# A change to a kernel

A Trainium2 kernel in raw Bass. Each change is traced through the code before it is run; then its result is given, and at the end why.

## The inputs

From the reference program:

~~~python
kernel_name = 'mk_adaln_d1_jaxref_r8_c0910b'
_drawn_inputs = setup_inputs
def setup_inputs(seed: int=0):
    np.random.seed(seed)
    _w = jnp.asarray
    def _L0_attn_setup():
        import jax, jax.numpy as jnp
        import numpy as np
        NUM_HEADS = 16
        BASE = 10000.0
        def _rope(t, cos_t, sin_t):
            k_max = t.shape[-1] // 2
            tr = t.reshape(*t.shape[:-1], k_max, 2)
            x0, x1 = (tr[..., 0], tr[..., 1])
            out = jnp.stack([cos_t * x0 - sin_t * x1, sin_t * x0 + cos_t * x1], axis=-1)
            return out.reshape(t.shape)
        key = jax.random.key(seed)
        ks = jax.random.split(key, 5)
        b, n, c = (4, 512, 128)
        return {'x': jax.random.normal(ks[0], (b, n, c), jnp.float32), 'W_qk': jax.random.normal(ks[1], (2 * c, c), jnp.float32) * 0.02, 'b_qk': jax.random.normal(ks[2], (2 * c,), jnp.float32) * 0.02, 'lepe_w': jax.random.normal(ks[3], (c, 1, 3), jnp.float32) * 0.1, 'lepe_b': jax.random.normal(ks[4], (c,), jnp.float32) * 0.02}
    _L0_attn_in = _L0_attn_setup()
    def _L0_ffn_setup():
        import jax, jax.numpy as jnp
        import numpy as np
        B, N, DIM = (2, 256, 128)
        HEADS, DIM_HEAD, EXPERTS = (8, 64, 8)
        SCALE = DIM_HEAD ** (-0.5)
        key = jax.random.key(seed)
        ks = jax.random.split(key, 6)
        dim_inner = HEADS * DIM_HEAD
        return {'x': jax.random.normal(ks[0], (B, N, DIM), jnp.float32), 'w_q': jax.random.normal(ks[1], (DIM, dim_inner), jnp.float32) * 0.02, 'w_k': jax.random.normal(ks[2], (DIM, dim_inner), jnp.float32) * 0.02, 'w_gate': jax.random.normal(ks[3], (DIM, HEADS * EXPERTS), jnp.float32) * 0.02, 'value_experts': jax.random.normal(ks[4], (EXPERTS, HEADS, DIM, DIM_HEAD), jnp.float32) * 0.02, 'output_experts': jax.random.normal(ks[5], (EXPERTS, HEADS, DIM_HEAD, DIM), jnp.float32) * 0.02}
    _L0_ffn_in = _L0_ffn_setup()
    _L0_c = _w((lambda *s: np.random.randn(*s).astype(np.float32) * 0.05)(4, 128))
    _L0_wmod = _w((lambda *s: np.random.randn(*s).astype(np.float32) * 0.05)(128, 6 * 128) * 128 ** (-0.5))
    _d = {'L0_attn_x': _L0_attn_in['x'], 'L0_attn_W_qk': _L0_attn_in['W_qk'], 'L0_attn_b_qk': _L0_attn_in['b_qk'], 'L0_attn_lepe_w': _L0_attn_in['lepe_w'], 'L0_attn_lepe_b': _L0_attn_in['lepe_b'], 'L0_ffn_w_q': _L0_ffn_in['w_q'], 'L0_ffn_w_k': _L0_ffn_in['w_k'], 'L0_ffn_w_gate': _L0_ffn_in['w_gate'], 'L0_ffn_value_experts': _L0_ffn_in['value_experts'], 'L0_ffn_output_experts': _L0_ffn_in['output_experts'], 'L0_c': _L0_c, 'L0_wmod': _L0_wmod}
    _x0 = _d['L0_attn_x']
    _d['L0_attn_x'] = jax.random.normal(jax.random.fold_in(jax.random.key(seed), 1), (4, 1024, 128), dtype=_x0.dtype)
    del _x0
    return _d
def setup_inputs(seed=0):
    import zlib
    import numpy as np
    out = dict(_drawn_inputs(seed))
    spreads = {}
    factors = {'L0_attn_W_qk': 8.0,
     'L0_attn_b_qk': 24.395,
     'L0_attn_lepe_b': 8.0,
     'L0_ffn_w_q': 8.0,
     'L0_ffn_w_k': 8.0,
     'L0_ffn_w_gate': 8.0,
     'L0_ffn_value_experts': 8.0,
     'L0_ffn_output_experts': 8.0}
    for name, (base, spread) in spreads.items():
        noise = np.random.default_rng([zlib.crc32(name.encode()), seed]).standard_normal(out[name].shape)
        drawn = base * np.exp(spread * noise) if base else spread * noise
        out[name] = jnp.asarray(drawn.astype(out[name].dtype))
    for name, factor in factors.items():
        out[name] = (out[name] * factor).astype(out[name].dtype)
    return out
~~~

## The kernel

This version passes the check below. Parts that the changes do not touch are left out, as marked.

~~~python
from contextlib import ExitStack
import numpy as np
import concourse.bass as bass
from concourse import mybir
B, N, C = 4, 1024, 128
T = N // 128
LH = 16
LD = C // LH
H, K, E = 8, 64, 8
HP = H // 2
EC = E * K // 128
SCALE = float(K) ** -0.5
EPS = 1e-5
MASKED = -1e30
SATURATED = 17.0
MOD_SA, MOD_CA, MOD_GA, MOD_SB, MOD_CB, MOD_GB = range(6)
CONSTS = {"ident": C, "rot": C, "rot_t": C, "same_head": C, "head_of": LH, "rank": E, "expert_of": EC,
          "causal": 128, "causal_t": 128, "row_of": H * 128}
KEPT = 7
CONST_AT = {n: sum(list(CONSTS.values())[:i]) for i, n in enumerate(CONSTS)}
MAX_ORDER = [4, 0, 5, 1, 6, 2, 7, 3]
KEY_ORDER = [0, 4, 1, 5, 2, 6, 3, 7]
HEAD_ORDER = [(what, n) for what, ns in (
# ... lines 24 to 28 left out
PROJECTED = [2, 3, 5, 7, 8, 8, 8, 8, 8]
VALUES_MAX = {(t, e): (h, n) for h, at in enumerate(
    (((4, 0), (4, 2), (4, 4), (4, 6), (5, 0), (5, 2), (5, 4), (5, 6)),
     ((6, 1), (6, 3), (6, 5), (6, 7), (7, 1), (7, 2), (7, 4), (7, 5)))) for n, (t, e) in enumerate(at)}
VALUES_ROW = {(6, 0): 0, (7, 7): 1}
P_AT = [128 * (T * j - j * (j - 1) // 2) for j in range(T + 1)]
SMALL_LOADS = 10
DVE_STEPS = 48
def adaln_block(nc, x, w_qk_t, b_q, b_k, lepe_w, lepe_b, w_q, w_k, w_gate, v_exp, o_exp, c_t, w_mod, consts, out):
    f32, bf16, u32, f32r = mybir.dt.float32, mybir.dt.bfloat16, mybir.dt.uint32, mybir.dt.float32r
    ALU, ACT, AX = mybir.AluOpType, mybir.ActivationFunctionType, mybir.AxisListType
    ctx = ExitStack()
    with ctx:
        def sb(name, shape, dt=f32):
            return ctx.enter_context(nc.sbuf_tensor(name, shape, dt))
        per_batch = {}
        def sem(name, per=0):
            made = ctx.enter_context(nc.semaphore(name))
            per_batch[id(made)] = per
            return made
        def own(h):
            return slice(K * (h % 2), K * (h % 2) + K)
        def other(h):
            return own(h + 1)
        def tiles(ap, w=C):
            return ap.rearrange("p (t c) -> p t c", c=w)
        small_loaded = sem("small_loaded")
        proj_loaded = sem("proj_loaded")
        silu_exp_ready = sem("silu_exp_ready")
        silu_ready = sem("silu_ready")
        mod_ps_ready = sem("mod_ps_ready")
        setup_ready = sem("setup_ready")
        wait_carried = sem("wait_carried")
        x_loaded = sem("x_loaded", 16)
        mod_picked = sem("mod_picked", 1)
        var_ready = sem("var_ready", 2)
        rstd_ready = sem("rstd_ready", 2)
        xn_ready = sem("xn_ready", 2 * T)
        xnT_ps = sem("xnT_ps", 2)
        hT_ready = sem("hT_ready", 1)
        h2T_ready = sem("h2T_ready", 1)
        hn_ps = sem("hn_ps", 1)
        hn_ready = sem("hn_ready", 1)
        q_ps = sem("q_ps", 1)
        k_ps = sem("k_ps", 1)
        qneg_ready = sem("qneg_ready", 1)
        kneg_ready = sem("kneg_ready", 1)
        qexp_ready = sem("qexp_ready", 1)
        kexp_ready = sem("kexp_ready", 1)
        qT_ready = sem("qT_ready", 1)
        k_ready = sem("k_ready", 1)
# ... lines 80 to 88 left out
        att_ps = sem("att_ps", 1)
# ... lines 90 to 95 left out
        logit_ps = sem("logit_ps", 1)
# ... lines 97 to 102 left out
        val_ps = sem("val_ps", T * E)
# ... lines 104 to 133 left out
        dve_step = sem("dve_step", DVE_STEPS)
# ... lines 135 to 137 left out
        def const(name, rows=128):
            at, tensor = CONST_AT[name], cst
            if at >= kept:
                at, tensor = at - kept, cst_once
            return tensor[0:rows, at:at + CONSTS[name]]
        ident = const("ident")
        wqk_sb = sb("wqk_sb", [C, 2 * C])
        bq_sb, bk_sb = sb("bq_sb", [C, 1]), sb("bk_sb", [1, C])
        bq1_sb, bqm_sb = sb("bq1_sb", [C, 1]), sb("bqm_sb", [C, 1])
        lw_sb, lb_sb = sb("lw_sb", [C, 3]), sb("lb_sb", [C, 1])
        wq_sb, wk_sb = sb("wq_sb", [C, H * K]), sb("wk_sb", [C, H * K])
        wg_sb = sb("wg_sb", [C, H * E])
        v_w = sb("v_w", [C, E, H * K])
        o_w = sb("o_w", [128, H * EC, C])
        cT_sb, sig_sb, silu_sb = sb("cT_sb", [C, B]), sb("sig_sb", [C, B]), sb("silu_sb", [C, B])
        mod_sb = sb("mod_sb", [C, 6, B])
        ga_row = sb("ga_row", [128, B, C])
        ident_b = sb("ident_b", [128, 128], bf16)
        causal_b, causal_tb = sb("causal_b", [128, 128], bf16), sb("causal_tb", [128, 128], bf16)
        row_of_b = sb("row_of_b", [H, H * 128], bf16)
        ones_sb = sb("ones_sb", [1, 128])
        half_sb = sb("half_sb", [128, T])
        x_sb, x1_sb = sb("x_sb", [128, T, C]), sb("x1_sb", [128, T, C])
        modb, gb_sb = sb("modb", [C, 6]), sb("gb_sb", [C, 1])
        stats, mv, ve = sb("stats", [128, T, 6]), sb("mv", [128, T, 2]), sb("ve", [128, T])
        rstd = sb("rstd", [128, T])
        p_sb = sb("p_sb", [128, 2, P_AT[T]])
        spare = p_sb[:, :, :].rearrange("p a n -> p (a n)")
        xn, att, x1_next = (tiles(spare[:, i * N:(i + 1) * N]) for i in range(3))
        conv, ke, qe, qT, kn = (spare[:, i * N:(i + 1) * N] for i in range(3, 8))
        lg, eq, mask = (spare[:, 4 * N + i * N // 2:4 * N + (i + 1) * N // 2].rearrange("p (t e) -> p t e", e=E)
                        for i in range(3))
        hT = sb("hT", [C, N + 2])
        h2T = sb("h2T", [C, N])
        selT = h2T[0:H, 0:N // 2].bitcast(bf16)
        v_sb = sb("v_sb", [128, T, H, K + 1])
        v_flat = v_sb[:, :, :, :].rearrange("p t h k -> p (t h k)")
        hn = v_flat[:, 0:T * (C + 1)].rearrange("p (t c) -> p t c", c=C + 1)
        yT, out_sb = v_flat[:, 2 * N:3 * N], tiles(v_flat[:, 3 * N:4 * N])
        o_sb = sb("o_sb", [128, T, H, K])
        qk = sb("qk", [128, 2, HP, N])
        q_hl, k_hh = sb("q_hl", [128, 3, N], f32r), sb("k_hh", [128, 3, N], f32r)
        q_hm, k_l1 = sb("q_hm", [128, 2, N], f32r), sb("k_l1", [128, 2, N], f32r)
        spread_all = qk[:, :, :, :].rearrange("p a h n -> p (a h) n")
        z, oT = spread_all[:, 0:4], spread_all[:, 4:8]
        wmod_sb, sign_sb = spread_all[:, 7, 0:6 * C], spread_all[:, 6, 0:B * C]
        cst_once = spread_all[:, 0:2, :].rearrange("p h n -> p (h n)")[:, 0:sum(CONSTS.values()) - kept]
        def wmod_view(m):
            return wmod_sb[:, m * C:(m + 1) * C]
        kv_sb, rkv_sb = sb("kv_sb", [C, C]), sb("rkv_sb", [C, C])
        kvz = sb("kvz", [C, C + LH])
        ksum = sb("ksum", [C, 1])
        den = sb("den", [128, T * LH])
        top, best, sel = sb("top", [128, T * H]), sb("best", [128, T * H]), sb("sel", [128, T * H])
        gate = sb("gate", [128, T * H])
        m8, mrow = sb("m8", [128, 2, T]), sb("mrow", [T, 2, 128], f32r)
        rden = sb("rden", [128, 2, 4])
        PS = ctx.enter_context(nc.psum_tensor("PS", [128, 8 * 512], f32))
        def bank(i, n=1):
            return PS[:, i * 512:(i + n) * 512]
        def max_slot(h, t):
            return bank(4 if h < 2 else 1, 2) if t >= 4 else bank(6 if h < 2 else 0)
        block = ctx.enter_context(nc.Block())
        class Counts:
            def __init__(self, eng, first=0):
                self.eng, self.held, self.start = eng, None, {}
                self.ahead = 0
                self.target = eng.alloc_register(f"{eng.engine.name}_target")
                for per in sorted({p for p in per_batch.values() if p}):
                    self.start[per] = eng.alloc_register(f"{eng.engine.name}_start_{per}")
                    eng.reg_mov(self.start[per], first * per)
            def __call__(self, sem, count):
                per = per_batch[id(sem)]
                count += any(sem is s for s in one_ahead.values()) + self.ahead * per
                assert count > 0
                if self.held != (per, count):
                    self.eng.reg_add(self.target, self.start[per], count)
                    self.held = (per, count)
                return self.target
            def next_batch(self):
                self.held = None
                for per, register in self.start.items():
                    self.eng.reg_add(register, register, per)
        @block.sync
        def _(sp):
            x_v = x.rearrange("b (t p) c -> b p t c", p=128)
            out_v = out.rearrange("b (t p) c -> b p t c", p=128)
            sp.dma_start(x_sb[:], x_v[0, :, :, :]).then_inc(x_loaded, 16)
            small = ((cT_sb[:], c_t), (wmod_sb, w_mod), (cst[:], consts[:, 0:kept]), (cst_once, consts[:, kept:]),
                     (wqk_sb[:], w_qk_t), (bq_sb[:], b_q), (bk_sb[:], b_k), (lw_sb[:], lepe_w), (lb_sb[:], lepe_b),
                     (wg_sb[:], w_gate))
            assert len(small) == SMALL_LOADS
            for dst, src in small:
                sp.dma_start(dst, src).then_inc(small_loaded, 16)
            for dst, src in ((wq_sb[:], w_q), (wk_sb[:], w_k), (v_w[:], v_exp), (o_w[:], o_exp)):
                sp.dma_start(dst, src).then_inc(proj_loaded, 16)
            upto = Counts(sp)
            sp.wait_ge(x1_ready, upto(x1_ready, 1))
            sp.dma_start(x_sb[:], x_v[1, :, :, :]).then_inc(x_loaded, 16)
            def batch(b, load_next):
                for h in range(H):
                    sp.wait_ge(maxrow_ready, upto(maxrow_ready, h + 1))
                    sp.dma_start(q_hm[other(h).start:other(h).start + 1, h % 2, :].bitcast(f32),
                                 mrow[:, h % 2, :].bitcast(f32)).then_inc(maxrow_in, 16)
                if load_next:
                    sp.wait_ge(x1_ready, upto(x1_ready, 2))
                    sp.dma_start(x_sb[:], x_v[b + 2, :, :, :]).then_inc(x_loaded, 16)
                sp.wait_ge(out_ready, upto(out_ready, 1))
                sp.dma_start(out_v[b, :, :, :], out_sb[:]).then_inc(out_stored, 16)
                upto.next_batch()
            with sp.Fori(0, B - 2) as b:
                batch(b, True)
            batch(B - 2, False)
            batch(B - 1, False)
            sp.wait_ge(out_stored, 16 * B + 1)
        @block.gpsimd
        def _(pool):
            upto = Counts(pool)
            def deviations():
                for k in range(2):
                    pool.wait_ge(var_ready, upto(var_ready, k + 1))
                    nc.gpsimd.tensor_tensor(rstd[:], ve[:], half_sb[:], ALU.pow).then_inc(rstd_ready, 1)
            def lower_keys(h):
                if h >= 2:
                    pool.wait_ge(k_lo_ready, upto(k_lo_ready, h))
                    pool.wait_ge(score_ps, upto(score_ps, T * (h - 1)))
                else:
                    pool.wait_ge(val_ready, upto(val_ready, T if h else 6))
                pool.wait_ge(k_hi_ready, upto(k_hi_ready, h + 1))
                nc.gpsimd.tensor_tensor(k_l1[own(h), h % 2, :], qk[own(h), 1, h // 2, :],
                                        k_hh[own(h), h % 3, :].bitcast(f32), ALU.subtract).then_inc(k_lo_ready, 1)
            def keep_x1():
                pool.wait_ge(x1_ready, upto(x1_ready, 1))
                pool.sem_inc(wait_carried, 1)
                nc.gpsimd.tensor_copy(x1_sb[:], x1_next).then_inc(x1_kept, 1)
            def batch(last):
                pool.wait_ge(gate_ready, upto(gate_ready, 1))
                for t in range(T):
                    if t == 6:
                        lower_keys(0)
                        pool.wait_ge(k_lo_ready, upto(k_lo_ready, 1))
                    pool.wait_ge(val_picked, upto(val_picked, (E - 1) * (t + 1)))
                    v_t = v_sb[:, t, :, 0:K]
                    g_t = gate[:, t * H:(t + 1) * H].unsqueeze(2).broadcast_to([128, H, K])
                    nc.gpsimd.tensor_tensor(v_t, v_t, g_t, ALU.mult).then_inc(val_ready, 1)
                for h in range(1, H):
                    lower_keys(h)
                if not last:
                    pool.wait_ge(k_lo_ready, upto(k_lo_ready, H))
                    upto.ahead = 1
                    deviations()
                    upto.ahead = 0
                    pool.wait_ge(out_ready, upto(out_ready, 1))
                    upto.ahead = 1
                    keep_x1()
                    upto.ahead = 0
                upto.next_batch()
            deviations()
            keep_x1()
            with pool.Fori(0, B - 1):
                batch(False)
            batch(True)
        @block.scalar
        def _(act):
            act.wait_ge(small_loaded, 16 * SMALL_LOADS)
            nc.scalar.activation(sig_sb[:], cT_sb[:], ACT.Exp, scale=-1.0).then_inc(silu_exp_ready, 1)
            act.wait_ge(setup_ready, 1)
            upto = Counts(act)
            def modulated():
                act.wait_ge(xnT_ps, upto(xnT_ps, 1))
                act.wait_ge(mod_picked, upto(mod_picked, 1))
                nc.scalar.activation(hT[:, 1:N + 1], bank(0, 2), ACT.Identity,
                                                      scale=modb[:, MOD_CA:MOD_CA + 1],
                                                      bias=modb[:, MOD_SA:MOD_SA + 1]).then_inc(hT_ready, 1)
                act.wait_ge(hT_ready, upto(hT_ready, 1))
                nc.scalar.activation(conv[:], hT[:, 1:N + 1], ACT.Identity,
                                                      scale=lw_sb[:, 1:2], bias=lb_sb[:]).then_inc(conv_mid, 1)
            def h_natural():
                act.wait_ge(hn_ps, upto(hn_ps, 1))
                nc.scalar.activation(hn[:, :, 0:C], tiles(bank(6, 2)), ACT.Copy).then_inc(hn_ready, 1)
            def exp_keys():
                act.wait_ge(k_ps, upto(k_ps, 1))
                nc.scalar.activation(ke, bank(6, 2), ACT.Relu, scale=-1.0).then_inc(kneg_ready, 1)
                act.wait_ge(kneg_ready, upto(kneg_ready, 1))
                nc.scalar.activation(ke, ke, ACT.Exp, scale=-1.0).then_inc(kexp_ready, 1)
            def exp_queries():
                act.wait_ge(q_ps, upto(q_ps, 1))
                nc.scalar.activation(qe, bank(6, 2), ACT.Relu, scale=-1.0, bias=bqm_sb[:]).then_inc(qneg_ready, 1)
                act.wait_ge(qneg_ready, upto(qneg_ready, 1))
                nc.scalar.activation(qe, qe, ACT.Exp, scale=-1.0).then_inc(qexp_ready, 1)
            def modulated_2():
                act.wait_ge(xnT_ps, upto(xnT_ps, 2))
                nc.scalar.activation(h2T[:], bank(6, 2), ACT.Identity,
                                                       scale=modb[:, MOD_CB:MOD_CB + 1],
                                                       bias=modb[:, MOD_SB:MOD_SB + 1]).then_inc(h2T_ready, 1)
            def double(h):
                act.wait_ge(oT_ps, upto(oT_ps, h // 2 + 1))
                if h >= 4:
                    act.wait_ge(z_ready, upto(z_ready, EC * (h - 3)))
                src = bank(2, 2)[K * (h % 2):K * (h % 2 + 1)]
                nc.scalar.activation(oT[0:K, h % 4, :], src, ACT.Copy)
                nc.scalar.activation(oT[K:2 * K, h % 4, :], src, ACT.Copy).then_inc(oT_ready, 1)
            def batch(last):
                def upper_parts(h, step):
                    q, k = qk[own(h), 0, h // 2, :], qk[own(h), 1, h // 2, :]
                    if step == 0:
                        if h >= 3:
                            act.wait_ge(score_ps, upto(score_ps, T * (h - 2)))
                        nc.scalar.activation(q_hl[own(h), h % 3, :], q, ACT.Copy).then_inc(q_hi_ready, 1)
                    elif step == 1:
                        nc.scalar.activation(k_hh[own(h), h % 3, :], k, ACT.Copy).then_inc(k_hi_ready, 1)
                    else:
                        nc.scalar.activation(k_hh[other(h), h % 3, :], k, ACT.Copy).then_inc(k_hh_ready, 1)
                def projected(t):
                    act.wait_ge(proj_ps, upto(proj_ps, t + 1))
                    nc.scalar.activation(qk[:, t % 2, t // 2, :], bank(4 + 2 * (t % 2), 2),
                                         ACT.Copy).then_inc(proj_ready, 1)
                projected(0)
                projected(1)
                act.wait_ge(top_ready, upto(top_ready, 1))
                nc.scalar.activation(gate[:], top[:], ACT.Exp, scale=-1.0).then_inc(topexp_ready, 1)
                act.wait_ge(out_stored, upto(out_stored, 0))
                for t in range(T):
                    act.wait_ge(val_ps, upto(val_ps, E * t + 1))
                    nc.scalar.activation(v_sb[:, t, :, 0:K], tiles(bank(E * t % 4), K), ACT.Copy).then_inc(val_first, 1)
                    for n in range(*PROJECTED[t:t + 2]):
                        projected(n)
                    if t == 1:
                        act.wait_ge(proj_ready, upto(proj_ready, 2))
                    if t in (1, 2):
                        for step in range(3):
                            upper_parts(t - 1, step)
                act.wait_ge(proj_ready, upto(proj_ready, 2 * HP))
                act.wait_ge(x1_kept, upto(x1_kept, 1))
                for h in range(H):
                    if h >= 2:
                        act.wait_ge(av_ps, upto(av_ps, 2 * (h - 1)))
                    for n, j in enumerate(KEY_ORDER):
                        act.wait_ge(score_ps, upto(score_ps, T * h + n + 1))
                        src = bank(3, 2)[:, 128 * j:N] if j < 4 else bank(5)[:, 128 * (j - 4):512]
                        nc.scalar.activation(p_sb[:, h % 2, P_AT[j]:P_AT[j + 1]], src, ACT.Exp,
                                             scale=SCALE).then_inc(prob_ready, 1)
                        if n in (1, 3, 5) and h + 2 < H:
                            upper_parts(h + 2, n // 2)
                        if h == H - 1 and n == 1:
                            act.wait_ge(selT_ps, upto(selT_ps, 1))
                            nc.scalar.activation(selT[:], bank(0, 2)[0:H], ACT.Copy).then_inc(selT_ready, 1)
                for what in (double, 0), (double, 1), modulated, h_natural, exp_keys, (double, 2), (double, 3), \
                        exp_queries, (double, 4), (double, 5), (double, 6), (double, 7), modulated_2:
                    if isinstance(what, tuple):
                        what[0](what[1])
                    elif not last:
                        upto.ahead = 1
                        what()
                        upto.ahead = 0
                act.wait_ge(z_used, upto(z_used, H * EC))
                act.wait_ge(gb_ready, upto(gb_ready, 1))
                nc.scalar.activation(yT, bank(0, 2), ACT.Copy, scale=gb_sb[:]).then_inc(yT_ready, 1)
                upto.next_batch()
            modulated()
            h_natural()
            exp_keys()
            exp_queries()
            modulated_2()
            with act.Fori(0, B - 1):
                batch(False)
            batch(True)
        @block.vector
        def _(dve):
            v = nc.vector
            steps = [0]
            for ahead in one_ahead.values():
                dve.sem_inc(ahead, 1)
            def link0(ins):
                steps[0] += 1
                ins.then_inc(dve_step, 1)
                dve.wait_ge(dve_step, steps[0])
# ... lines 415 to 440 left out
            def clamp(ap, sign):
                link0(v.tensor_scalar(sign, ap, 0.0, 2.0, ALU.is_ge, ALU.mult))
                link0(v.tensor_scalar(sign, sign, -1.0, None, ALU.add))
                link0(v.tensor_tensor(ap, ap, sign, ALU.mult))
                link0(v.tensor_scalar(ap, ap, 0.25, None, ALU.max))
                link0(v.tensor_tensor(ap, ap, sign, ALU.mult))
            clamp(mod_sb[:, MOD_GB, :], sign_sb[:, 0:B])
            clamp(ga_row[:].rearrange("p b c -> p (b c)"), sign_sb[:])
            v.memset(ve[:], 1.0).then_inc(setup_ready, 1)
            dve.wait_ge(setup_ready, 1)
            base = steps[0]
            upto = Counts(dve)
            links = [0]
            def link(ins):
                links[0] += 1
                ins.then_inc(dve_step, 1)
                dve.wait_ge(dve_step, upto(dve_step, base + links[0] - upto.ahead * DVE_STEPS))
            def variances(src):
                for t in range(T):
                    last = v.bn_stats(stats[:, t, :], src[:, t, :])
                link(last)
                dve.sem_inc(wait_carried, 1)
                for t in range(T):
                    last = v.bn_aggr(mv[:, t, :], stats[:, t, :])
                link(last)
                v.tensor_scalar(ve[:], mv[:, :, 1], EPS, None, ALU.add).then_inc(var_ready, 1)
            def normalised(src, k):
                dve.wait_ge(rstd_ready, upto(rstd_ready, k + 1))
                for t in range(T):
                    v.tensor_scalar(xn[:, t, :], src[:, t, :], mv[:, t, 0:1], rstd[:, t:t + 1],
                                                     ALU.subtract, ALU.mult).then_inc(xn_ready, 1)
            def first_norm(nb):
                link(v.tensor_copy(modb[:], mod_sb[:, :, bass.ds(nb, 1)].rearrange("p m b -> p (m b)")))
                dve.sem_inc(mod_picked, 1)
                dve.wait_ge(x_loaded, upto(x_loaded, 16))
                variances(x_sb)
            def first_norm_2():
                normalised(x_sb, 0)
            def h_ones():
                v.memset(hn[:, :, C:C + 1], 1.0)
            def keys():
                dve.wait_ge(kexp_ready, upto(kexp_ready, 1))
                v.scalar_tensor_tensor(kn, bank(6, 2), 1.0, ke, ALU.add, ALU.max).then_inc(k_ready, 1)
            def queries():
                dve.wait_ge(qexp_ready, upto(qexp_ready, 1))
                v.scalar_tensor_tensor(qT, bank(6, 2), bq1_sb[:], qe, ALU.add, ALU.max).then_inc(qT_ready, 1)
            def keys_values():
                dve.wait_ge(kv_ps, upto(kv_ps, 1))
                v.tensor_tensor(kv_sb[:], bank(6)[:, 0:C], const("same_head"), ALU.mult).then_inc(kv_ready, 1)
                link(v.tensor_copy(ksum[:], bank(6)[:, C:C + 1]))
                v.tensor_scalar(kvz[:, C:C + LH], const("head_of"), ksum[:], None, ALU.mult).then_inc(kmean_ready, 1)
            def rotated():
                dve.wait_ge(rkv_ps, upto(rkv_ps, 1))
                v.tensor_copy(rkv_sb[:], bank(7)[:, 0:C]).then_inc(rkv_ready, 1)
            def rotated_back():
                dve.wait_ge(rrkv_ps, upto(rrkv_ps, 1))
                v.tensor_copy(kvz[:, 0:C], bank(6)[:, 0:C]).then_inc(rrkv_ready, 1)
                dve.wait_ge(den_ps, upto(den_ps, 1))
                v.tensor_scalar(den[:], bank(7)[:, 0:T * LH], 1e-6, None, ALU.add).then_inc(den_ready, 1)
                dve.wait_ge(den_ready, upto(den_ready, 1))
                link(v.reciprocal(den[:], den[:]))
            def convolved():
                dve.wait_ge(conv_mid, upto(conv_mid, 1))
                link(v.scalar_tensor_tensor(conv[:], hT[:, 0:N], lw_sb[:, 0:1], conv[:], ALU.mult, ALU.add))
                v.scalar_tensor_tensor(conv[:], hT[:, 2:N + 2], lw_sb[:, 2:3], conv[:],
                                                          ALU.mult, ALU.add).then_inc(conv_ready, 1)
            def attended():
                dve.wait_ge(att_ps, upto(att_ps, 1))
                att_h = att[:].rearrange("p t (h d) -> p (t h) d", d=LD)
                v.tensor_tensor(att_h, tiles(bank(6, 2), LD), den[:].unsqueeze(2).broadcast_to([128, T * LH, LD]),
                                ALU.mult).then_inc(att_ready, 1)
            def residual():
                dve.wait_ge(conv_ps, upto(conv_ps, 1))
                link(v.tensor_tensor(att[:], att[:], tiles(bank(6, 2)), ALU.add))
            def residual_2(nb):
                link(v.tensor_tensor(att[:], att[:], ga_row[:, bass.ds(nb, 1), :].broadcast_to([128, T, C]), ALU.mult))
            def residual_3():
                v.tensor_tensor(x1_next[:], att[:], x_sb[:], ALU.add).then_inc(x1_ready, 1)
            def residual_stats():
                dve.wait_ge(x1_ready, upto(x1_ready, 1))
                variances(x1_next)
            def second_norm():
                normalised(x1_next, 1)
            def batch(b, last):
                dve.wait_ge(logit_ps, upto(logit_ps, 1))
                link(v.tensor_scalar(lg[:], tiles(bank(2), E), SATURATED, None, ALU.min))
                v.tensor_reduce(top[:], lg[:], AX.X, ALU.max).then_inc(top_ready, 1)
                dve.wait_ge(top_ready, upto(top_ready, 1))
                link(v.tensor_tensor(eq[:], lg[:], top[:].unsqueeze(2).broadcast_to([128, T * H, E]), ALU.is_equal))
                link(v.tensor_tensor(eq[:], eq[:], const("rank").unsqueeze(1).broadcast_to([128, T * H, E]), ALU.mult))
                link(v.tensor_reduce(best[:], eq[:], AX.X, ALU.max))
                v.tensor_scalar(sel[:], best[:], -1.0, float(E), ALU.mult, ALU.add)
                link(v.tensor_tensor(mask[:], eq[:], best[:].unsqueeze(2).broadcast_to([128, T * H, E]), ALU.is_equal))
# ... lines 534 to 536 left out
                def maxima(h, ns):
                    for n in ns:
                        t = MAX_ORDER[n]
                        dve.wait_ge(max_ps, upto(max_ps, T * h + n + 1))
                        v.tensor_reduce(m8[:, h % 2, t:t + 1], max_slot(h, t)[:, 0:128 * (t + 1)], AX.X, ALU.max).then_inc(max_ready, 1)
                def max_row(h):
                    dve.wait_ge(maxrow_ps, upto(maxrow_ps, h + 1))
                    if h >= 2:
                        dve.wait_ge(maxrow_in, upto(maxrow_in, 16 * (h - 1)))
                    v.tensor_scalar(mrow[:, h % 2, :], max_slot(h, 0)[0:T, 0:128], -1.0, None,
                                                         ALU.mult).then_inc(maxrow_ready, 1)
                def lower_queries(h):
                    dve.wait_ge(q_hi_ready, upto(q_hi_ready, h + 1))
                    v.tensor_tensor(q_hl[other(h), h % 3, :], qk[own(h), 0, h // 2, :],
                                    q_hl[own(h), h % 3, :].bitcast(f32), ALU.subtract).then_inc(q_lo_ready, 1)
                def upper_queries(h):
                    if h >= 2:
                        dve.wait_ge(score_ps, upto(score_ps, T * (h - 1)))
                    v.tensor_copy(q_hm[own(h), h % 2, :], q_hl[own(h), h % 3, :].bitcast(f32)).then_inc(q_hm_ready, 1)
                for t in range(T):
# ... lines 557 to 561 left out
                    for e in range(1, E):
                        dve.wait_ge(val_ps, upto(val_ps, E * t + e + 1))
                        dve.sem_inc(wait_carried, 1)
                        pick = mask[:, t * H:(t + 1) * H, e:e + 1].bitcast(u32).broadcast_to([128, H, K])
# ... lines 566 to 623 left out
                    v.scalar_tensor_tensor(z[:, n % 4, :], bank(4, 2), const("expert_of")[:, c:c + 1], oT[:, h % 4, :],
                                           ALU.is_equal, ALU.mult).then_inc(z_ready, 1)
                    if n == 2:
                        heads_out(H - 1, 1)
                    if not last:
                        upto.ahead = 1
                        for step in between.get(n, ()):
                            step()
                        upto.ahead = 0
                dve.wait_ge(y_ps, upto(y_ps, 1))
                dve.wait_ge(x1_kept, upto(x1_kept, 1))
                v.tensor_tensor(out_sb, x1_sb[:], tiles(bank(2, 2)), ALU.add).then_inc(out_ready, 1)
                if not last:
                    assert links[0] == DVE_STEPS, links[0]
                upto.next_batch()
            first_norm(0)
            first_norm_2()
            h_ones()
            keys()
            queries()
            keys_values()
            rotated()
            convolved()
            rotated_back()
            attended()
            residual()
            residual_2(0)
            residual_3()
            residual_stats()
            second_norm()
            base, links[0] = base + links[0], 0
            with dve.Fori(0, B - 1) as b:
                batch(b, False)
            links[0] = 0
            batch(B - 1, True)
        @block.tensor
        def _(pe):
            mm = nc.tensor.matmul
            pe.wait_ge(silu_ready, 1)
            for m in range(6):
                mm(bank(0)[:, m * B:(m + 1) * B], wmod_view(m), silu_sb[:], start=True, stop=True)
# ... lines 665 to 669 left out
            upto = Counts(pe)
            def transpose_tiles(first, src, signal, width=128, waits=None):
                for t in range(T):
                    if waits:
                        waits(t)
                    last = nc.tensor.transpose(bank(first, 2)[0:width, t * 128:(t + 1) * 128], src(t), ident)
                last.then_inc(signal, 1)
            def x_turned():
                transpose_tiles(0, lambda t: xn[:, t, :], xnT_ps,
                                waits=lambda t: pe.wait_ge(xn_ready, upto(xn_ready, t + 1)))
            def h_turned():
                pe.wait_ge(hT_ready, upto(hT_ready, 1))
                transpose_tiles(6, lambda t: hT[:, 1 + t * 128:1 + (t + 1) * 128], hn_ps)
            def keys():
                pe.wait_ge(hn_ready, upto(hn_ready, 1))
                for i in range(2):
                    mm(bank(6 + i), ones_sb[:], bk_sb[:].unsqueeze(1).broadcast_to([1, 4, C]), start=True, stop=True)
                    for t in range(4):
                        n = 4 * i + t
                        last = mm(bank(6 + i)[:, t * C:(t + 1) * C], hT[:, 1 + n * 128:1 + (n + 1) * 128],
                                  wqk_sb[:, C:2 * C], start=False, stop=True, skip_group_check=True)
                last.then_inc(k_ps, 1)
            def queries():
                pe.wait_ge(k_ready, upto(k_ready, 1))
                for i in range(2):
                    last = mm(bank(6 + i), wqk_sb[:, 0:C], hT[:, 1 + i * 512:1 + (i + 1) * 512], start=True, stop=True)
                last.then_inc(q_ps, 1)
            def keys_values():
                pe.wait_ge(qT_ready, upto(qT_ready, 1))
                for t in range(T):
                    last = mm(bank(6)[:, 0:C + 1], kn[:, t * C:(t + 1) * C], hn[:, t, :], start=t == 0, stop=t == T - 1)
                last.then_inc(kv_ps, 1)
            def rotated():
                pe.wait_ge(kv_ready, upto(kv_ready, 1))
                mm(bank(7)[:, 0:C], const("rot_t"), kv_sb[:], start=True, stop=True).then_inc(rkv_ps, 1)
            def rotated_back():
                pe.wait_ge(rkv_ready, upto(rkv_ready, 1))
                pe.wait_ge(kmean_ready, upto(kmean_ready, 1))
                mm(bank(6)[:, 0:C], const("rot"), rkv_sb[:], start=True, stop=True).then_inc(rrkv_ps, 1)
                for t in range(T):
                    last = mm(bank(7)[:, t * LH:(t + 1) * LH], qT[:, t * 128:(t + 1) * 128], kvz[:, C:C + LH],
                              start=True, stop=True)
                last.then_inc(den_ps, 1)
            def attended():
                pe.wait_ge(rrkv_ready, upto(rrkv_ready, 1))
                pe.wait_ge(den_ready, upto(den_ready, 1))
                for t in range(T):
                    last = mm(bank(6, 2)[:, t * C:(t + 1) * C], qT[:, t * 128:(t + 1) * 128], kvz[:, 0:C],
                              start=True, stop=True)
                last.then_inc(att_ps, 1)
            def conv_turned():
                pe.wait_ge(conv_ready, upto(conv_ready, 1))
                pe.wait_ge(att_ready, upto(att_ready, 1))
                transpose_tiles(6, lambda t: conv[:, t * 128:(t + 1) * 128], conv_ps)
            def x1_turned():
                transpose_tiles(6, lambda t: xn[:, t, :], xnT_ps,
                                waits=lambda t: pe.wait_ge(xn_ready, upto(xn_ready, T + t + 1)))
            def projection(t):
                if t >= 2:
                    pe.wait_ge(proj_ready, upto(proj_ready, t - 1))
                w = (wq_sb, wk_sb)[t % 2][:, t // 2 * 128:(t // 2 + 1) * 128]
                for i in range(2):
                    last = mm(bank(4 + 2 * (t % 2) + i), w, h2T[:, i * 512:(i + 1) * 512], start=True, stop=True)
                last.then_inc(proj_ps, 1)
            def batch(last_batch):
                def max_tile(h, n):
# ... lines 736 to 750 left out
                    mm(dst[:, w - 128:w], ident_b[:], causal_b[:], start=False, stop=True,
                                       skip_group_check=True).then_inc(max_ps, 1)
                def max_row(h):
                    pe.wait_ge(max_ready, upto(max_ready, T * (h + 1)))
                    if h == 1:
                        pe.wait_ge(maxrow_in, upto(maxrow_in, 16))
                    nc.tensor.transpose(max_slot(h, 0)[0:T, 0:128], m8[:, h % 2, :], ident).then_inc(maxrow_ps, 1)
# ... lines 758 to 795 left out
                for t in range(T):
                    for e in range(E):
                        n = E * t + e
                        if n == 2:
                            pe.wait_ge(top_ready, upto(top_ready, 1))
                        if n >= 4:
                            t4, e4 = divmod(n - 4, E)
                            if e4:
                                pe.wait_ge(val_picked, upto(val_picked, (E - 1) * t4 + e4))
                            else:
                                pe.wait_ge(val_first, upto(val_first, t4 + 1))
                        mm(bank(n % 4), h2T[:, t * 128:(t + 1) * 128], v_w[:, e, :],
                                          start=True, stop=True).then_inc(val_ps, 1)
                        if e == 1:
                            for n in range(*PROJECTED[t:t + 2]):
                                projection(n)
                        if VALUES_MAX.get((t, e)) == (0, 0):
                            pe.wait_ge(proj_ready, upto(proj_ready, 2 * HP))
                        if (t, e) in VALUES_MAX:
                            max_tile(*VALUES_MAX[t, e])
                        if (t, e) in VALUES_ROW:
                            max_row(VALUES_ROW[t, e])
# ... lines 818 to 838 left out
                def turn_pair(h):
                    if h:
                        pe.wait_ge(oT_ready, upto(oT_ready, h))
                    pe.wait_ge(o_ready, upto(o_ready, 2 * (h + 2)))
                    transpose_tiles(2, lambda t: o_sb[:, t, h:h + 2, :].rearrange("p h k -> p (h k)"), oT_ps)
                def spread_experts(h):
                    if h:
                        pe.wait_ge(z_ready, upto(z_ready, EC * h))
                    for i in range(2):
                        last = mm(bank(4 + i), row_of_b[:, h * 128:(h + 1) * 128], selT[:, i * 512:(i + 1) * 512],
                                  start=True, stop=True)
                    last.then_inc(selB_ps, 1)
# ... lines 851 to 885 left out
                if not last_batch:
                    upto.ahead = 1
                    pe.wait_ge(h2T_ready, upto(h2T_ready, 1))
                    projection(0)
                    upto.ahead = 0
# ... lines 891 to 895 left out
                    upto.ahead = 0
                upto.next_batch()
            for step in (x_turned, h_turned, keys, queries, keys_values, rotated, rotated_back, attended, conv_turned,
                         x1_turned):
                step()
            pe.wait_ge(h2T_ready, upto(h2T_ready, 1))
            pe.wait_ge(proj_loaded, 16 * 4)
            projection(0)
            projection(1)
            with pe.Fori(0, B - 1):
                batch(False)
            batch(True)
def constants():
    p = np.arange(128)
    theta = (np.float32(1.0) / np.float32(10000.0) ** (np.arange(C // 2, dtype=np.float32) / np.float32(C // 2)))
    cos, sin = np.cos(theta.astype(np.float32)), np.sin(theta.astype(np.float32))
    rot = np.zeros((C, C), np.float32)
    even = 2 * np.arange(C // 2)
    rot[even, even], rot[even, even + 1], rot[even + 1, even], rot[even + 1, even + 1] = cos, -sin, sin, cos
# ... lines 915 to 926 left out
def kernel(L0_attn_x, L0_attn_W_qk, L0_attn_b_qk, L0_attn_lepe_w, L0_attn_lepe_b, L0_ffn_w_q, L0_ffn_w_k,
# ... lines 928 to 936 left out
        w_q=L0_ffn_w_q, w_k=L0_ffn_w_k, w_gate=L0_ffn_w_gate,
        v_exp=np.asarray(L0_ffn_value_experts).transpose(2, 0, 1, 3).reshape(C, E, H * K),
        o_exp=np.asarray(L0_ffn_output_experts).reshape(EC, 2, H, K, C).transpose(1, 3, 2, 0, 4).reshape(
            128, H * EC, C),
# ... lines 941 to 944 left out
    aps = {n: nc.dram_tensor(n, a.shape, mybir.dt.from_np(a.dtype), kind="ExternalInput").ap()
           for n, a in arrays.items()}
    out = nc.dram_tensor("out", (B, N, C), mybir.dt.float32, kind="ExternalOutput").ap()
# ... lines 948 to 950 left out
~~~

## The check

Each version is built for the chip and then run in the instruction-level simulator with its race detector on. The run must end, and the outputs must be finite and agree with the reference within bounds. A version can fail by a data race, a semaphore race, a deadlock, NaN or inf, wrong values, a read of memory that it has not written, or a refusal by the build. The simulator fills memory that was never written with NaN and refuses most reads of bytes that still belong to an earlier tile.

## Change 1, to the kernel above

~~~diff
--- before.py
+++ after.py
@@ -41,6 +41,9 @@
     with ctx:
         def sb(name, shape, dt=f32):
             return ctx.enter_context(nc.sbuf_tensor(name, shape, dt))
+        def in_one_place(name, shape, dt, name_2, shape_2, dt_2):
+            at = -(-nc.sbuf_base // 32) * 32
+            return sb(name, shape, dt), nc.alloc_sbuf_tensor_at(name_2, shape_2, dt_2, offset=at)
         per_batch = {}
         def sem(name, per=0):
             made = ctx.enter_context(nc.semaphore(name))
@@ -58,6 +61,7 @@
         silu_ready = sem("silu_ready")
         mod_ps_ready = sem("mod_ps_ready")
         setup_ready = sem("setup_ready")
+        v_hi_ready = sem("v_hi_ready")
         wait_carried = sem("wait_carried")
         x_loaded = sem("x_loaded", 16)
         mod_picked = sem("mod_picked", 1)
@@ -67,6 +71,10 @@
         xnT_ps = sem("xnT_ps", 2)
         hT_ready = sem("hT_ready", 1)
         h2T_ready = sem("h2T_ready", 1)
+        h2_hi_ready = sem("h2_hi_ready", 1)
+        h2_lo_ready = sem("h2_lo_ready", 1)
+        v_loaded_again = sem("v_loaded_again", 16)
+        v_lo_ready = sem("v_lo_ready", E)
         hn_ps = sem("hn_ps", 1)
         hn_ready = sem("hn_ready", 1)
         q_ps = sem("q_ps", 1)
@@ -147,7 +155,7 @@
         lw_sb, lb_sb = sb("lw_sb", [C, 3]), sb("lb_sb", [C, 1])
         wq_sb, wk_sb = sb("wq_sb", [C, H * K]), sb("wk_sb", [C, H * K])
         wg_sb = sb("wg_sb", [C, H * E])
-        v_w = sb("v_w", [C, E, H * K])
+        v_hi = sb("v_hi", [C, E, H * K], f32r)
         o_w = sb("o_w", [128, H * EC, C])
         cT_sb, sig_sb, silu_sb = sb("cT_sb", [C, B]), sb("sig_sb", [C, B]), sb("silu_sb", [C, B])
         mod_sb = sb("mod_sb", [C, 6, B])
@@ -161,15 +169,16 @@
         modb, gb_sb = sb("modb", [C, 6]), sb("gb_sb", [C, 1])
         stats, mv, ve = sb("stats", [128, T, 6]), sb("mv", [128, T, 2]), sb("ve", [128, T])
         rstd = sb("rstd", [128, T])
-        p_sb = sb("p_sb", [128, 2, P_AT[T]])
+        p_sb, p_rounded = in_one_place("p_sb", [128, 2, P_AT[T]], f32, "p_rounded", [128, 2, P_AT[T]], f32r)
         spare = p_sb[:, :, :].rearrange("p a n -> p (a n)")
         xn, att, x1_next = (tiles(spare[:, i * N:(i + 1) * N]) for i in range(3))
         conv, ke, qe, qT, kn = (spare[:, i * N:(i + 1) * N] for i in range(3, 8))
-        lg, eq, mask = (spare[:, 4 * N + i * N // 2:4 * N + (i + 1) * N // 2].rearrange("p (t e) -> p t e", e=E)
+        lg, eq, mask = (spare[:, 3 * N + i * N // 2:3 * N + (i + 1) * N // 2].rearrange("p (t e) -> p t e", e=E)
                         for i in range(3))
         hT = sb("hT", [C, N + 2])
-        h2T = sb("h2T", [C, N])
-        selT = h2T[0:H, 0:N // 2].bitcast(bf16)
+        selT_all, h2_hi = in_one_place("selT_all", [128, 2 * N], bf16, "h2_hi", [C, N], f32r)
+        h2T, h2_lo, selT = spare[:, 0:N], p_rounded[:, 0, N:2 * N], selT_all[0:H, 0:N]
+        v_again, v_lo = (p[:, 1, 0:E * H * K].rearrange("p (e n) -> p e n", e=E) for p in (p_sb, p_rounded))
         v_sb = sb("v_sb", [128, T, H, K + 1])
         v_flat = v_sb[:, :, :, :].rearrange("p t h k -> p (t h k)")
         hn = v_flat[:, 0:T * (C + 1)].rearrange("p (t c) -> p t c", c=C + 1)
@@ -181,6 +190,7 @@
         spread_all = qk[:, :, :, :].rearrange("p a h n -> p (a h) n")
         z, oT = spread_all[:, 0:4], spread_all[:, 4:8]
         wmod_sb, sign_sb = spread_all[:, 7, 0:6 * C], spread_all[:, 6, 0:B * C]
+        v_once = spread_all[:, 2:6].rearrange("p h n -> p (h n)").rearrange("p (e n) -> p e n", e=E)
         cst_once = spread_all[:, 0:2, :].rearrange("p h n -> p (h n)")[:, 0:sum(CONSTS.values()) - kept]
         def wmod_view(m):
             return wmod_sb[:, m * C:(m + 1) * C]
@@ -214,6 +224,8 @@
                     self.eng.reg_add(self.target, self.start[per], count)
                     self.held = (per, count)
                 return self.target
+            def enter_loop(self):
+                self.held = None
             def next_batch(self):
                 self.held = None
                 for per, register in self.start.items():
@@ -229,34 +241,44 @@
             assert len(small) == SMALL_LOADS
             for dst, src in small:
                 sp.dma_start(dst, src).then_inc(small_loaded, 16)
-            for dst, src in ((wq_sb[:], w_q), (wk_sb[:], w_k), (v_w[:], v_exp), (o_w[:], o_exp)):
+            for dst, src in ((wq_sb[:], w_q), (wk_sb[:], w_k), (v_once, v_exp), (o_w[:], o_exp)):
                 sp.dma_start(dst, src).then_inc(proj_loaded, 16)
             upto = Counts(sp)
+            sp.wait_ge(att_ps, upto(att_ps, 1))
+            sp.dma_start(v_again, v_exp).then_inc(v_loaded_again, 16)
             sp.wait_ge(x1_ready, upto(x1_ready, 1))
             sp.dma_start(x_sb[:], x_v[1, :, :, :]).then_inc(x_loaded, 16)
-            def batch(b, load_next):
+            def batch(b, load_next, again):
                 for h in range(H):
                     sp.wait_ge(maxrow_ready, upto(maxrow_ready, h + 1))
                     sp.dma_start(q_hm[other(h).start:other(h).start + 1, h % 2, :].bitcast(f32),
                                  mrow[:, h % 2, :].bitcast(f32)).then_inc(maxrow_in, 16)
+                if again:
+                    sp.wait_ge(att_ps, upto(att_ps, 2))
+                    sp.dma_start(v_again, v_exp).then_inc(v_loaded_again, 16)
                 if load_next:
                     sp.wait_ge(x1_ready, upto(x1_ready, 2))
                     sp.dma_start(x_sb[:], x_v[b + 2, :, :, :]).then_inc(x_loaded, 16)
                 sp.wait_ge(out_ready, upto(out_ready, 1))
                 sp.dma_start(out_v[b, :, :, :], out_sb[:]).then_inc(out_stored, 16)
                 upto.next_batch()
+            upto.enter_loop()
             with sp.Fori(0, B - 2) as b:
-                batch(b, True)
-            batch(B - 2, False)
-            batch(B - 1, False)
+                batch(b, True, True)
+            batch(B - 2, False, True)
+            batch(B - 1, False, False)
             sp.wait_ge(out_stored, 16 * B + 1)
         @block.gpsimd
         def _(pool):
             upto = Counts(pool)
-            def deviations():
-                for k in range(2):
-                    pool.wait_ge(var_ready, upto(var_ready, k + 1))
-                    nc.gpsimd.tensor_tensor(rstd[:], ve[:], half_sb[:], ALU.pow).then_inc(rstd_ready, 1)
+            def deviation(k):
+                pool.wait_ge(var_ready, upto(var_ready, k + 1))
+                nc.gpsimd.tensor_tensor(rstd[:], ve[:], half_sb[:], ALU.pow).then_inc(rstd_ready, 1)
+            def lower_values(experts):
+                pool.wait_ge(v_loaded_again, upto(v_loaded_again, 16))
+                for e in experts:
+                    nc.gpsimd.tensor_tensor(v_lo[:, e, :], v_again[:, e, :], v_hi[:, e, :].bitcast(f32),
+                                            ALU.subtract).then_inc(v_lo_ready, 1)
             def lower_keys(h):
                 if h >= 2:
                     pool.wait_ge(k_lo_ready, upto(k_lo_ready, h))
@@ -285,15 +307,22 @@
                 if not last:
                     pool.wait_ge(k_lo_ready, upto(k_lo_ready, H))
                     upto.ahead = 1
-                    deviations()
+                    deviation(0)
+                    lower_values(range(E // 2))
+                    deviation(1)
+                    lower_values(range(E // 2, E))
                     upto.ahead = 0
                     pool.wait_ge(out_ready, upto(out_ready, 1))
                     upto.ahead = 1
                     keep_x1()
                     upto.ahead = 0
                 upto.next_batch()
-            deviations()
+            deviation(0)
+            deviation(1)
             keep_x1()
+            pool.wait_ge(v_hi_ready, 1)
+            lower_values(range(E))
+            upto.enter_loop()
             with pool.Fori(0, B - 1):
                 batch(False)
             batch(True)
@@ -327,9 +356,11 @@
                 nc.scalar.activation(qe, qe, ACT.Exp, scale=-1.0).then_inc(qexp_ready, 1)
             def modulated_2():
                 act.wait_ge(xnT_ps, upto(xnT_ps, 2))
-                nc.scalar.activation(h2T[:], bank(6, 2), ACT.Identity,
+                nc.scalar.activation(h2T, bank(6, 2), ACT.Identity,
                                                        scale=modb[:, MOD_CB:MOD_CB + 1],
                                                        bias=modb[:, MOD_SB:MOD_SB + 1]).then_inc(h2T_ready, 1)
+                act.wait_ge(h2T_ready, upto(h2T_ready, 1))
+                nc.scalar.activation(h2_hi[:], h2T, ACT.Copy).then_inc(h2_hi_ready, 1)
             def double(h):
                 act.wait_ge(oT_ps, upto(oT_ps, h // 2 + 1))
                 if h >= 4:
@@ -398,7 +429,10 @@
             h_natural()
             exp_keys()
             exp_queries()
+            act.wait_ge(proj_loaded, 16 * 4)
+            nc.scalar.activation(v_hi[:], v_once, ACT.Copy).then_inc(v_hi_ready, 1)
             modulated_2()
+            upto.enter_loop()
             with act.Fori(0, B - 1):
                 batch(False)
             batch(True)
@@ -521,6 +555,9 @@
                 variances(x1_next)
             def second_norm():
                 normalised(x1_next, 1)
+            def lower_h2():
+                dve.wait_ge(h2_hi_ready, upto(h2_hi_ready, 1))
+                v.tensor_tensor(h2_lo, h2T, h2_hi[:].bitcast(f32), ALU.subtract).then_inc(h2_lo_ready, 1)
             def batch(b, last):
                 dve.wait_ge(logit_ps, upto(logit_ps, 1))
                 link(v.tensor_scalar(lg[:], tiles(bank(2), E), SATURATED, None, ALU.min))
@@ -630,6 +667,10 @@
                         for step in between.get(n, ()):
                             step()
                         upto.ahead = 0
+                if not last:
+                    upto.ahead = 1
+                    lower_h2()
+                    upto.ahead = 0
                 dve.wait_ge(y_ps, upto(y_ps, 1))
                 dve.wait_ge(x1_kept, upto(x1_kept, 1))
                 v.tensor_tensor(out_sb, x1_sb[:], tiles(bank(2, 2)), ALU.add).then_inc(out_ready, 1)
@@ -651,7 +692,9 @@
             residual_3()
             residual_stats()
             second_norm()
+            lower_h2()
             base, links[0] = base + links[0], 0
+            upto.enter_loop()
             with dve.Fori(0, B - 1) as b:
                 batch(b, False)
             links[0] = 0
@@ -804,8 +847,14 @@
                                 pe.wait_ge(val_picked, upto(val_picked, (E - 1) * t4 + e4))
                             else:
                                 pe.wait_ge(val_first, upto(val_first, t4 + 1))
-                        mm(bank(n % 4), h2T[:, t * 128:(t + 1) * 128], v_w[:, e, :],
-                                          start=True, stop=True).then_inc(val_ps, 1)
+                        if t == 0:
+                            pe.wait_ge(v_lo_ready, upto(v_lo_ready, e + 1))
+                            if e == 0:
+                                pe.wait_ge(h2_lo_ready, upto(h2_lo_ready, 1))
+                        hi, lo = (part[:, t * 128:(t + 1) * 128] for part in (h2_hi, h2_lo))
+                        mm(bank(n % 4), lo, v_hi[:, e, :], start=True, stop=False)
+                        mm(bank(n % 4), hi, v_hi[:, e, :], start=False, stop=False)
+                        mm(bank(n % 4), hi, v_lo[:, e, :], start=False, stop=True).then_inc(val_ps, 1)
                         if e == 1:
                             for n in range(*PROJECTED[t:t + 2]):
                                 projection(n)
@@ -902,6 +951,7 @@
             pe.wait_ge(proj_loaded, 16 * 4)
             projection(0)
             projection(1)
+            upto.enter_loop()
             with pe.Fori(0, B - 1):
                 batch(False)
             batch(True)
~~~

### Trace

1. The hunks in order.
- `in_one_place` puts two SBUF handles at one offset.
- New semaphores are `v_hi_ready` (one-off), `h2_hi_ready` and `h2_lo_ready` (1 per batch), `v_loaded_again` (16) and `v_lo_ready` (E = 8).
- `v_w` becomes `v_hi` (f32r).
- `p_rounded` (f32r) lies over `p_sb`; `lg, eq, mask` move from 4N to 3N.
- `h2T` becomes `spare[:, 0:N]`, `h2_lo` is `p_rounded[:, 0, N:2N]`, and `h2_hi` shares its place with `selT_all`. `v_again` and `v_lo` are the first 4096 columns of half 1. `v_once` is `spread_all[:, 2:6]`.
- `enter_loop` clears `held`.
- SP loads `v_once`, then `v_again` once per batch after `att_ps`.
- Pool splits `deviations` and adds `lower_values`.
- Act adds the `h2_hi` and `v_hi` copies; DVE adds `lower_h2`.
- PE issues three f32r matmuls per value tile, with two new waits at t = 0.

2. Map of `spare`, in floats. P_AT runs 0, 1024, 1920, 2688, 3328, 3840, 4224, 4480, 4608, so half 1 starts at 4608 and the total is 9216. xn and h2T hold 0..1024, att and h2_lo 1024..2048, x1_next 2048..3072, conv 3072..4096. lg is 3072..3584, eq 3584..4096, mask 4096..4608. ke is 4096..5120, qe ends at 6144, qT at 7168, kn at 8192. v_again and v_lo are 4608..8704. Mask ends exactly where v_again begins, so these two are disjoint.

3. Space. `v_hi` takes the 16 KiB of `v_w`. `selT_all` takes 2048 × 2 = 4096 bytes, the same as the old `h2T`. `p_rounded` and `h2_hi` lie on existing bytes, so no growth is visible.

4. Does the `v_again` DMA overwrite live data? SP waits `upto(att_ps, 1)` in the prologue and `upto(att_ps, 2)` in batch b, that is b+2. At that point `attended` has read qT, and `keys_values` had read kn earlier on PE, where matmuls complete in order. DVE's read of ke precedes `k_ready`, and its read of qe precedes `qT_ready`; PE waits on both before `att_ps`. The old half-1 probabilities were consumed before ke, qT and kn could be placed there. The DMA destination is free.

5. Counts for `v_loaded_again`: one prologue DMA, two from `Fori(0, B - 2)`, one from `batch(B - 2, False, True)`, none in the last, so 64. Pool waits for 16 in the prologue, then with `ahead` for 16(b+2) at b = 0, 1, 2, which gives 32, 48, 64. Could two loads be in flight on this semaphore? The next load needs the next `att_ps`. In the loop that comes after PE's value matmuls of the batch between, and those waited on all eight `v_lo_ready`. Full landing of the earlier load is therefore already known.

6. Deadlock through the split on Pool? `deviation(0)` comes first. `lower_values(range(E // 2))` then waits for a DMA that needs `att_ps`, whose printed producers need `rstd_ready` 1 but not `deviation(1)`. SP reaches its `att_ps` wait after eight `maxrow_ready`, all from the current batch, and Pool has issued every `lower_keys` by then. `deviation(1)` follows. In the prologue Pool waits `v_hi_ready`, which Act gives after `exp_queries` and `proj_loaded` 64; the four DMAs behind that wait on no engine. No cycle forms.

7. `v_once` covers qk slots 2..5, while `cst_once` has 0..1, `sign_sb` 6 and `wmod_sb` 7. Act reads it into `v_hi` after the 64. The printed writers of qk are Act's `projected`, later on the same strict FIFO and beyond the `h2T_ready` wait, and DVE's z, later still. Other setup lines are left out and not guessed at.

8. Is `h2T` over `xn` safe? Act writes it after `xnT_ps` 2, signalled by the last transpose of `x1_turned`, so PE has finished reading xn. Act then waits `h2T_ready` before reading it for `h2_hi`, which closes the same-engine read after write. DVE waits `h2_hi_ready`, reads both and writes `h2_lo` over att, whose last reader is its own `residual_3`; an `x1_ready` wait stands between. `x1_next`, which Pool copies later, is not touched.

9. Do the probabilities destroy `h2T`, `h2_lo` or `v_lo` too early? Act's head-0 writes wait `score_ps`. The printed value loop also contains all remaining projections (PROJECTED reaches 8), and scores follow it. In-order matmul completion makes the first `score_ps` cover those reads. Head 1 writes half 1 later still. `x1_next` stays guarded by `x1_kept`.

10. Mask was at 5120 in half 1 and is now in half 0, touched first by KEY_ORDER's j = 5 (3840..4224) at n = 3. Are all DVE picks done? Act reads head 0's first scores from `bank(3, 2)`, and value tile n = 63 uses bank 63 % 4 = 3, read by the very last pick. Refilling bank 3 with scores therefore already requires that pick to be finished. `score_tile` and the PE lines ahead of its calls are left out, so the PE wait itself is unseen; the bank reuse in the passing version needs it.

11. lg and eq over conv: DVE waited `conv_ps` in `residual`, after PE's last conv read. Mask over the low part of ke: ke was consumed before `k_ready`. Both are dead when `logit_ps` opens the batch.

12. `selT` against `h2_hi`. The Act write at h = 7, n = 1 follows head-7 score signals, later than PE's value reads of `h2_hi`. In the other direction, the old `modulated_2` wrote `h2T` over `selT`, under `xnT_ps` 2. The new `h2_hi` write follows that same wait and one more, so it needs no new ordering.

13. DVE position: `lower_h2` stands after all z writes and the `between` steps and before `y_ps`. Act runs `modulated_2` before it waits `z_used` and makes yT, so it does not wait for y or `out_ready`. `lower_h2` has no `link`, so the assertion on 48 steps holds.

14. PE counts: at t = 0 it waits `v_lo_ready` for 8b + e + 1 and `h2_lo_ready` for b + 1. The prologue supplies 8 and 1, and each of three non-last batches supplies 8 and 1 more, for 32 and 4. `v_hi` is ordered for PE through Pool's `v_hi_ready` wait. Every byte read has been written.

15. Operands. `v_lo`, `h2_lo`, `h2_hi` and `v_hi` are all written through f32r handles, as `k_l1` and `k_hh` already are on Pool and Act. Pool touches SBUF only. `v_lo` over `v_again` is elementwise at identical addresses, each expert slice once. Per bank the flags are start true, false, false with 512 columns, one bank. The Trainium skill's "PSUM — Partial Sum Buffer" page describes exactly this accumulation: clear and overwrite, then add. The sum lo·hi + hi·hi + hi·lo drops only lo·lo, which is tiny.

16. `enter_loop` makes the first target in each body be recomputed; otherwise a register cached in the prologue could go stale on trip two. It only adds a register operation.

17. Weighing: no fault was found. The riskiest access is the reload into `v_again` over qT and kn, closed by `sp.wait_ge(att_ps, upto(att_ps, 2))`. Next is mask in half 0, closed by the reuse of bank 3. What remains is the builder's handling of two handles at one offset and the hidden PE lines. The forecast is a pass.

Verdict before the run: it passes the check (chance of passing: 85 in 100).

### Result

The version passed the check.

## Why change 1 passed

A near version failed with a data race:

~~~text
PsumBankConflict: PSUM bank conflict (core 0): DVE READ(PS) and the earlier PE WRITE(PS) both use PSUM bank 2, partitions 0-31, and nothing orders them: the earlier instruction is PE instruction #1218 and engine DVE is only synchronized with PE instructions through #1208.
Prior Instruction I-3554 :  PE Matmult out=[dt.float32@PS_set+1472:[[4096, 128], [1, 64]]] in=[dt.float32@wg_sb_set:[[64, 128], [1, 64]], dt.float32@p_sb_set+896:[[9216, 128], [1, 128]]] start_tensor_calc=True stop_tensor_calc=True tile_size=(128, 128) tile_position=(0, 0)  update:S[logit_ps]++1
[cut]
~~~

From that version to this one:

~~~diff
--- before.py
+++ after.py
@@ -225,4 +225,6 @@
                     self.held = (per, count)
                 return self.target
+            def enter_loop(self):
+                self.held = None
             def next_batch(self):
                 self.held = None
@@ -261,4 +263,5 @@
                 sp.dma_start(out_v[b, :, :, :], out_sb[:]).then_inc(out_stored, 16)
                 upto.next_batch()
+            upto.enter_loop()
             with sp.Fori(0, B - 2) as b:
                 batch(b, True, True)
@@ -320,4 +323,5 @@
             pool.wait_ge(v_hi_ready, 1)
             lower_values(range(E))
+            upto.enter_loop()
             with pool.Fori(0, B - 1):
                 batch(False)
@@ -429,4 +433,5 @@
             nc.scalar.activation(v_hi[:], v_once, ACT.Copy).then_inc(v_hi_ready, 1)
             modulated_2()
+            upto.enter_loop()
             with act.Fori(0, B - 1):
                 batch(False)
@@ -690,4 +695,5 @@
             lower_h2()
             base, links[0] = base + links[0], 0
+            upto.enter_loop()
             with dve.Fori(0, B - 1) as b:
                 batch(b, False)
@@ -946,4 +952,5 @@
             projection(0)
             projection(1)
+            upto.enter_loop()
             with pe.Fori(0, B - 1):
                 batch(False)
~~~

The easiest break is the cached target in `Counts`. `__call__` emits `reg_add` only if `self.held != (per, count)`. Before this change DVE's last prologue target was `upto(rstd_ready, k + 1)` with k = 1, key (2, 2). The change appends `lower_h2()`, whose `upto(h2_hi_ready, 1)` leaves (1, 1). The loop body opens with `upto(logit_ps, 1)`, also (1, 1). Without `enter_loop` the Python test finds them equal and no `reg_add` goes at the head of the body. Trip one is right by luck. Trip two inherits whatever target the end of the previous trip left; likely 1 from `upto(x1_kept, 1)`, where `logit_ps` needs 2. The membership of `one_ahead` is not printed.

The near version's message fits: the PE matmul that updates `logit_ps` writes bank 2, and DVE reads that bank synchronized only through PE #1208, not #1218. The pair is named; the trip is likely the second. `upto.enter_loop()` sets `held = None`, so the `reg_add` stands inside the loop.

Act likely does not share the fault. `upto(h2T_ready, 1)` now leaves (1, 1), and `projected(0)` asks first for `upto(proj_ps, 1)`. The declaration of `proj_ps` is left out, but `projected` waits for up to 2 * HP = 8 of its counts in each batch, so its key should be (8, 1), which differs.

On a chip. No chip run of this version is shown, and a pass in the simulator leaves that open.

The trace in hindsight. The forecast was right. Step 16 decided it: it says the prologue register "could go stale on trip two", which is the real mechanism, but it compares no keys and never finds DVE's (1, 1) against (1, 1). Step 17 then ranks the `v_again` reload and mask as riskiest and omits the cache. Recounted, 4608 floats per half, 64 for `v_loaded_again`, 32 for `v_lo_ready` and 4 for `h2_lo_ready` are right.

Step 7's list of the writers of qk is false by omission: Act's `double` also writes it, through `oT = spread_all[:, 4:8]`, which shares slots 4 and 5 with `v_once`. Its conclusion stands, because `double` comes after the `v_hi` copy on Act and beyond the `h2T_ready` wait. Step 6's ordering of Pool's `lower_keys` before SP's `att_ps` wait is not established by printed lines. Step 10 rests on left-out `score_tile`, and step 7 on left-out setup lines. The pass settles, for the simulator, the two handles at one offset and the hidden PE waits.

To carry over. When a change adds a wait before a loop whose targets are cached at build time, compare the cache key left by the last prologue call with the first key asked in the body, on each engine: if equal, the register update is missing from the head of the body on every trip, and the later trips wait for whatever target the trip before left.
